# A change to a kernel

A Trainium2 kernel in raw Bass. Each change is traced through the code before it is run; then its result is given, and at the end why.

## The inputs

From the reference program:

~~~python
kernel_name = 'mk_flamingo_gated_d1_seqx_r8_78bc29'
~~~

The reference program's inputs, by name, type and shape:

~~~text
x: float32 [4, 512, 128]
ctx_768: float32 [4, 77, 96]
g_xattn: float32 [1]
g_ffn: float32 [1]
L0_xattn_Wq: float32 [128, 512]
L0_xattn_Wk: float32 [96, 512]
L0_xattn_Wv: float32 [96, 512]
L0_xattn_Wo: float32 [512, 128]
L0_xattn_bo: float32 [128]
L0_ffn_Wr: float32 [128, 8]
L0_ffn_W1: float32 [8, 128, 512]
L0_ffn_b1: float32 [8, 512]
L0_ffn_W2: float32 [8, 512, 128]
L0_ffn_b2: float32 [8, 128]
~~~

## The kernel

This version passes the check below. Parts that the changes do not touch are left out, as marked.

~~~python
from contextlib import ExitStack
import concourse.bass as bass
from concourse import mybir
F32 = mybir.dt.float32
BF16 = mybir.dt.bfloat16
I32 = mybir.dt.int32
ALU = mybir.AluOpType
ACT = mybir.ActivationFunctionType
AX = mybir.AxisListType.X
P = 128
EPS = 1e-5
def flamingo_block(nc, x, ctx_t, g_xattn, g_ffn, Wq_t, Wk_t, Wv_t, Wo, bo, Wr, W1b1, W2, b2, out):
    B, S, D = x.shape
    C, _, L = ctx_t.shape
    INNER = Wq_t.shape[0]
    DH = 64
    H = INNER // DH
    E, F, _ = W2.shape
    assert W1b1.shape == (E, P, F + F // P)
    T = B * S // P
    NPAIR = T // 2
    PAIRS_PER_BATCH = S // P // 2
    HC = INNER // P
    HPC = P // DH
    FC = F // P
    HL = H * L
    HALF = HL // 2
    NCH = -(-HL // P)
    LASTC = HL - (NCH - 1) * P
    BL = B * L
    SCALE = float(DH) ** -0.5
    NTOK = B * S
    REGION = NTOK
    NJ = T + E - 1
    ROW = D + 4
    MEAN, RSTD, GATE, TOKEN = D, D + 1, D + 2, D + 3
    NW = 6
    DROP = float(2 * NTOK)
# ... lines 39 to 42 left out
    scratch = nc.dram_tensor("expert_rows", [E * REGION, ROW], F32, kind="Internal").ap()
    with ExitStack() as es:
        def sb(name, shape, dt=F32):
            return es.enter_context(nc.sbuf_tensor(name, shape, dt))
        def sem(name):
            return es.enter_context(nc.semaphore(name))
# ... lines 49 to 54 left out
        vo = sb("vo", [C, H, D])
        A = sb("A", [P, B * HL])
        vwT = sb("vwT", [P, B, HL])
        vw = sb("vw", [P, B, NCH, D])
        wr_sb = sb("wr_sb", [P, E])
        w2_sb = sb("w2_sb", [P, E * FC * D])
        b2_bc = sb("b2_bc", [P, E * D])
        gates = sb("gates", [P, 2])
        tg = sb("tg", [P, 2])
# ... lines 64 to 88 left out
        rows = sb("rows", [P, T, ROW])
# ... lines 90 to 99 left out
        first_max = sb("first_max", [P, 2])
        onehot = sb("onehot", [P, 2, E], BF16)
        running = sb("running", [P, T + 1, E], BF16)
        lexp = sb("lexp", [P, 2, E])
        lsum = sb("lsum", [P, 2])
        place = sb("place", [P, 2, E])
        place_i = sb("place_i", [P, 2], I32)
        payload = sb("payload", [P, 2, ROW])
        cnt = sb("cnt", [P, E])
        above = sb("above", [P, E, T])
        ntiles = sb("ntiles", [P, E])
        cum_in = sb("cum_in", [P, E])
        deltas = sb("deltas", [P, 3, E - 1])
        passed = sb("passed", [P, NJ, E - 1])
# ... lines 114 to 137 left out
        BOUNDED = "the plan keeps every tile inside its expert's region and experts between 0 and E - 1"
        bank = es.enter_context(nc.psum_tensor("bank", [P, 8, 512], F32))
        PT0, PT1, ATT, MISC = 4, 5, 6, 7
        ctx_in, wq_in, wk_in, wv_in, wo_in = (sem(n) for n in ("ctx_in", "wq_in", "wk_in", "wv_in", "wo_in"))
        x_in = [sem(f"x_in{b}") for b in range(B)]
        gates_in, wr_in, bo_in, b2_in, w2_in = (sem(n) for n in ("gates_in", "wr_in", "bo_in", "b2_in", "w2_in"))
        pads_out, bias_row_in = sem("pads_out"), sem("bias_row_in")
        def sems(*names):
            return [sem(n) for n in names]
        def sem2(name):
            return [sem(f"{name}{s}") for s in range(2)]
        def semk(name):
            return [sem(f"{name}{k}") for k in range(NW)]
        memsets, consts, setup_ready, setup_act, setup_dve, tanh_ready, bo4_ready, b2_scaled = sems(
            "memsets", "consts", "setup_ready", "setup_act", "setup_dve", "tanh_ready", "bo4_ready", "b2_scaled")
# ... lines 153 to 165 left out
        payload_ready = sem2("payload_ready")
# ... lines 167 to 170 left out
        h_ready, hbias_ready, hid_ready = semk("h_ready"), semk("hbias_ready"), semk("hid_ready")
        y_ready, ybias_ready, eout_ready, stored = semk("y_ready"), semk("ybias_ready"), semk("eout_ready"), semk("stored")
        HPB = H // HPC
        k_side = [("qk", i, i, ("dve", "act")[i % 2]) for i in range(HPC)]
        k_side += [("A", h, (2 + h) % 8, ("dve", "act")[h % 2]) for h in range(H)]
        v_side = [("vo", i, 4 + i, "dve") for i in range(HPC)]
        v_side += [("vwT", h, (ATT, MISC)[h % 2], "dve") for h in range(H)]
        v_side += [("vw", b, (ATT, MISC, PT0, PT1)[b % 4], ("dve", "act")[b % 2]) for b in range(B)]
        v_side += [("vw_last", 0, ATT, "dve")]
        groups = k_side + v_side
        def emptied(eng, n):
            who = groups[n][3]
            count = sum(1 for g in groups[:n + 1] if g[3] == who)
            eng.wait_ge(setup_act if who == "act" else setup_dve, count)
        def group(what, index):
            return next(n for n, g in enumerate(groups) if g[:2] == (what, index))
        LATE = group("vwT", 5)
        def last_in_bank(b, before):
            return max((n for n, g in enumerate(groups[:before]) if g[2] == b), default=None)
        def empty(eng, src_bank, what, i):
            act = eng is nc.scalar
            def copy(dst, src, scale=None):
                if act:
                    return nc.scalar.activation(dst, src, ACT.Copy, scale=1.0 if scale is None else scale)
                if scale is None:
                    return nc.vector.tensor_copy(dst, src)
                return nc.vector.tensor_scalar(dst, src, scale, None, ALU.mult)
# ... lines 198 to 209 left out
        def fixed_wait(eng):
            eng.wait_ge(consts, 1)
        def one(t, lo=0, hi=D):
            return lambda tensor: tensor[:, bass.ds(t, 1), lo:hi].rearrange("p o d -> p (o d)")
        LOOP = (4, NPAIR - 2)
        def pairs(eng, pair):
            for j in range(LOOP[0]):
                pair(j)
            with eng.Fori(*LOOP) as j:
                pair(j)
            pair(NPAIR - 2)
            pair(NPAIR - 1)
        def runs(j, lag=0, ahead=0):
            return not isinstance(j, int) or (j >= lag and j + ahead < NPAIR)
        def normalise_x(dve, p, first=False):
            if not first:
                dve.wait_ge(xT_ready, p)
            for i in range(2):
                step = nc.vector.tensor_scalar(xn[:, i, :], one(2 * p + i)(x_sb), one(2 * p + i, 0, 1)(mv1),
                                               rstd1[:, bass.ds(2 * p + i, 1)], ALU.subtract, ALU.mult)
            step.then_inc(xn_ready, 1)
        def copy_xT(dve, p):
            dve.wait_ge(xT_ready, p + 1)
            nc.vector.tensor_copy(xnT[:, :, :].rearrange("p i k -> p (i k)"), bank[:, MISC, 0:2 * P]).then_inc(xnT_ready, 1)
        def head_max(dve, p, s):
            dve.wait_ge(scores_ready[s], p + 1)
            nc.vector.tensor_reduce(negmax[:, s, :].rearrange("p (b h) -> p b h", b=2),
                                    bank[:, 2 * s:2 * s + 2, 0:HALF].rearrange("p b (h l) -> p b h l", l=L),
                                    AX, ALU.max, negate=True).then_inc(max_ready[s], 1)
        def invert_sums(dve, p, s):
            dve.wait_ge(exp_ready[s], p + 1)
            nc.vector.reciprocal(rsum[:, s, :], expsum[:, s, :]).then_inc(rsum_ready[s], 1)
        def residual(dve, p, s):
            dve.wait_ge(attn_ready[s], p + 1)
            nc.vector.tensor_tensor(one(2 * p + s)(rows), bank[:, ATT, 0:D], one(2 * p + s)(x_sb), ALU.add)\
                .then_inc(resid_ready[s], 1)
        def residual_stats(dve, p, s):
            fixed_wait(dve)
            dve.wait_ge(resid_ready[s], p + 1)
            nc.vector.bn_stats(stats2[:, s, :], one(2 * p + s)(rows)).then_inc(stats2_ready[s], 1)
        def aggregate_x2(dve, r):
            for i in range(2):
                fixed_wait(dve)
                dve.wait_ge(stats2_ready[i], r + 1)
                step = nc.vector.bn_aggr(mv2[:, i, :], stats2[:, i, :])
            step.then_inc(mv2_ready, 1)
        def normalise_x2(dve, r):
            dve.wait_ge(rstd2_ready, r + 1)
            for i in range(2):
                step = nc.vector.tensor_scalar(xn2[:, i, :], one(2 * r + i)(rows), mv2[:, i, 0:1], mv2[:, i, 1:2],
                                               ALU.subtract, ALU.mult)
            step.then_inc(xn2_ready, 1)
            nc.vector.tensor_copy(rows[:, bass.ds(2 * r, 2), MEAN:RSTD + 1], mv2[:, :, :]).then_inc(stats_in_rows, 1)
        def copy_x2T(dve, r):
            dve.wait_ge(x2T_ready, r + 1)
            nc.vector.tensor_copy(xn2T[:, :, :].rearrange("p i k -> p (i k)"), bank[:, MISC, 0:2 * P]).then_inc(xn2T_ready, 1)
        def by_expert(v):
            return v.unsqueeze(1).to_broadcast([P, 2, E])
        def by_token(v):
            return v.unsqueeze(2).to_broadcast([P, 2, E])
        def router_logits():
            return bank[:, MISC, 0:2 * E].rearrange("p (i e) -> p i e", i=2)
        def max_logit(dve, r):
            dve.wait_ge(logits_ready, r + 1)
            nc.vector.tensor_reduce(neg_lmax[:, :], router_logits(), AX, ALU.max, negate=True).then_inc(neg_lmax_ready, 1)
        def subtract_max(dve, r):
            dve.wait_ge(neg_lmax_ready, r + 1)
            if not (isinstance(r, int) and r < 1):
                dve.wait_ge(lexp_ready, r)
            nc.vector.tensor_tensor(below_max[:, :, :], router_logits(), by_token(neg_lmax[:, :]), ALU.add).then_inc(below_ready, 1)
        def mark_maxima(dve, r):
            dve.wait_ge(below_ready, r + 1)
            nc.vector.scalar_tensor_tensor(is_max[:, :, :], below_max[:, :, :], 0.0, by_expert(rev[:, :]),
                                           ALU.is_equal, ALU.mult).then_inc(marks_ready, 1)
        def first_maximum(dve, r):
            dve.wait_ge(marks_ready, r + 1)
            nc.vector.tensor_reduce(first_max[:, :], is_max[:, :, :], AX, ALU.max).then_inc(first_ready, 1)
        def mark_expert(dve, r):
            dve.wait_ge(first_ready, r + 1)
            nc.vector.tensor_tensor(onehot[:, :, :], by_expert(rev[:, :]), by_token(first_max[:, :]), ALU.is_equal)\
                .then_inc(onehot_ready, 1)
        def count_tokens(dve, r, i):
            dve.wait_ge(running_ready[0], r + 1) if i else dve.wait_ge(onehot_ready, r + 1)
            nc.vector.tensor_tensor(one(2 * r + i + 1, 0, E)(running), one(2 * r + i, 0, E)(running),
                                    onehot[:, i, :], ALU.add).then_inc(running_ready[i], 1)
        def own_rank(dve, r, b=MISC):
            dve.wait_ge(rank_ready, r + 1)
            nc.vector.tensor_tensor(place[:, :, :], bank[:, b, 0:2 * E].rearrange("p (i e) -> p i e", i=2),
                                    onehot[:, :, :], ALU.mult).then_inc(rank_read, 1)
        def sum_exps(dve, r):
            dve.wait_ge(lexp_ready, r + 1)
            nc.vector.reduce_sum(lsum[:, :], lexp[:, :, :], AX).then_inc(lsum_ready, 1)
        def gate(dve, r):
            dve.wait_ge(lsum_ready, r + 1)
            nc.vector.reciprocal(rows[:, bass.ds(2 * r, 2), GATE:GATE + 1], lsum[:, :].unsqueeze(2)).then_inc(gate_ready, 1)
        def send_payload(dve, r, i):
            if not (isinstance(r, int) and r < 1):
                dve.wait_ge(scattered[i], 16 * r)
            dve.wait_ge(rank_read, r + 1)
            nc.vector.tensor_reduce(place_i[:, i:i + 1], place[:, i, :], AX, ALU.max)
            dve.wait_ge(gate_ready, r + 1)
            dve.wait_ge(stats_in_rows, r + 1)
            nc.vector.tensor_copy(payload[:, i, :], one(2 * r + i, 0, ROW)(rows)).then_inc(payload_ready[i], 1)
        def slots(eng, slot, table=None, lag=0):
            def three(j, k, q, n=3):
                at = [None] * n
                skip = lag if isinstance(j, int) and j < lag else 0
                if table is not None:
                    _, at[skip:] = nc.values_load_multi_w_load_instructions(
                        table[0:1, bass.ds(j + skip - lag, n - skip)], engines=[eng.engine], min_val=0,
                        max_val=table_end[table.name], skip_runtime_bounds_check_because=BOUNDED)
                for i in range(n):
                    slot(j + i, (k + i) % NW, q + (k + i) // NW, at[i])
            def peeled(lo, hi):
                for j in range(lo, hi, 3):
                    three(j, j % NW, j // NW, min(3, hi - j))
            peeled(0, NW + 1)
            with eng.Fori(1, (NJ - 4) // NW) as q:
                for k in range(1, NW + 1, 3):
                    three(NW * q + k, k, q)
            peeled((NJ - 4) // NW * NW + 1, NJ)
        block = es.enter_context(nc.Block())
        @block.sync
        def _(sp):
# ... lines 334 to 342 left out
            for e in range(E):
                sp.dma_start(scratch[e * REGION:e * REGION + P, :], pad[:, :]).then_inc(pads_out, 16)
            sp.wait_ge(bo4_ready, 1)
            sp.dma_start(vw[LASTC:LASTC + 1, :, NCH - 1, :], bo4[:, :, :]).then_inc(bias_row_in, 16)
            sp.dma_start(b2_bc[:, :], b2.rearrange("(o e) d -> o (e d)", o=1).partition_broadcast(P)).then_inc(b2_in, 16)
            sp.dma_start(w2_sb[:, :].rearrange("p (e c d) -> p e c d", e=E, c=FC),
                         W2.rearrange("e (c p) d -> p e c d", p=P)).then_inc(w2_in, 16)
            def where(j, what, n):
                _, at = nc.values_load_multi_w_load_instructions(
                    where_i[0:1, what:what + 1, bass.ds(j, n)].rearrange("p o n -> p (o n)"), engines=[sp.engine],
                    min_val=0, max_val=(E * REGION - P, (E - 1) * P)[what], skip_runtime_bounds_check_because=BOUNDED)
                return at
            def load_w1(k, at):
                sp.dma_start(w1_sb[:, k, :], W1b1.rearrange("e p f -> (e p) f")[bass.ds(at, P), :]).then_inc(w1_in[k], 16)
            def load_rows(k, at):
                sp.dma_start(erows[:, k, :], scratch[bass.ds(at, P), :]).then_inc(erows_in[k], 16)
            def load_three(j, k, q, n=3):
                w1_at, rows_at = where(j, 1, n), where(j, 0, n)
                for i in range(n):
                    sp.wait_ge(hbias_ready[k + i], q)
                    load_w1(k + i, w1_at[i])
                    sp.wait_ge(eout_ready[k + i], q)
                    load_rows(k + i, rows_at[i])
# ... lines 366 to 382 left out
        def _(pool):
            nc.gpsimd.memset(ones_bf[:, :], 1.0).then_inc(memsets, 1)
            nc.gpsimd.memset(ident[:, :], 0.0).then_inc(memsets, 1)
            nc.gpsimd.memset(tri[:, :], 1.0).then_inc(memsets, 1)
            nc.gpsimd.memset(region_at[:, :], 0.0).then_inc(memsets, 1)
            nc.gpsimd.memset(pad[:, :], 0.0).then_inc(memsets, 1)
            nc.gpsimd.memset(minus_half[:, :], -0.5).then_inc(consts, 1)
            nc.gpsimd.memset(eps[:, :], EPS).then_inc(consts, 1)
            pool.wait_ge(memsets, 4)
            nc.gpsimd.affine_select(out=ident[:, :], in_=ident[:, :], compare_op=ALU.not_equal, fill=1.0,
                                    base=0, pattern=[[-1, P]], channel_multiplier=1).then_inc(consts, 1)
            nc.gpsimd.affine_select(out=tri[:, :], in_=tri[:, :], compare_op=ALU.is_gt, fill=0.0,
                                    base=0, pattern=[[1, P]], channel_multiplier=-1).then_inc(consts, 1)
            def count_up(dst, step, n, base=0, per_partition=0):
                nc.gpsimd.iota(dst, [[step, n]], base=base, channel_multiplier=per_partition,
                               allow_small_or_imprecise_dtypes=True).then_inc(consts, 1)
# ... lines 399 to 404 left out
            count_up(rows[:, :, TOKEN:TOKEN + 1].rearrange("p t o -> p (t o)"), P, T, per_partition=1)
            nc.gpsimd.memset(ones8[:, :], 1.0).then_inc(consts, 1)
            nc.gpsimd.memset(running[:, 0, :], 0.0).then_inc(consts, 1)
            nc.gpsimd.memset(probs[:, :, HL:HL + 1], 1.0).then_inc(consts, 1)
            pool.wait_ge(consts, CONSTS)
            for n, (lo, hi) in enumerate(((0, S // P), (S // P, T))):
                pool.wait_ge(var1_ready, n + 1)
                nc.gpsimd.tensor_tensor(rstd1[:, lo:hi], rstd1[:, lo:hi], minus_half[:, lo:hi], ALU.pow).then_inc(rstd1_ready, 1)
            def normalise(p, s):
                pool.wait_ge(rsum_ready[s], p + 1)
                v = probs[:, s, 0:HL].rearrange("p (h l) -> p h l", h=H)
                nc.gpsimd.tensor_tensor(v, v, rsum[:, s, :].unsqueeze(2).to_broadcast([P, H, L]), ALU.mult)\
                    .then_inc(probs_ready[s], 1)
            def invert_std(r):
                pool.wait_ge(mv2_ready, r + 1)
                nc.gpsimd.tensor_tensor(var2[:, :].unsqueeze(2), mv2[:, :, 1:2], eps[:, :].unsqueeze(2), ALU.add)\
                    .then_inc(var2_ready, 1)
                pool.wait_ge(var2_ready, r + 1)
                nc.gpsimd.tensor_tensor(mv2[:, :, 1:2], var2[:, :].unsqueeze(2), minus_half[:, 0:2].unsqueeze(2), ALU.pow)\
                    .then_inc(rstd2_ready, 1)
            def scatter(i, placed):
                fixed_wait(pool)
                pool.wait_ge(payload_ready[i], placed)
                nc.gpsimd.indirect_dma_start(scratch, bass.IndirectOffsetOnAxis(place_i[:, i:i + 1], 0),
                                             payload[:, i, :], None,
                                             bounds_check=E * REGION - 1, oob_is_err=False)\
                    .then_inc(scattered[i], 16)
            def pair(j, placed):
                normalise(j, 0)
                if runs(j, lag=3):
                    scatter(0, placed)
                normalise(j, 1)
                if runs(j, lag=1):
                    invert_std(j - 1)
                if runs(j, lag=3):
                    scatter(1, placed)
            pool.wait_ge(pads_out, 16 * E)
            for j in range(LOOP[0]):
                pair(j, j - 2)
            with pool.Fori(LOOP[0] - 2, LOOP[1] - 2) as placed:
                pair(placed + 2, placed)
            pair(NPAIR - 2, NPAIR - 4)
            pair(NPAIR - 1, NPAIR - 3)
            scatter(0, NPAIR - 2)
            scatter(1, NPAIR - 2)
            invert_std(NPAIR - 1)
            for placed in (NPAIR - 1, NPAIR):
                for i in range(2):
                    scatter(i, placed)
            def store(k, uses):
                fixed_wait(pool)
                pool.wait_ge(eout_ready[k], uses)
                nc.gpsimd.indirect_dma_start(out_rows, bass.IndirectOffsetOnAxis(token_i[:, k:k + 1], 0),
                                             eout[:, k, :], None, bounds_check=NTOK - 1, oob_is_err=False)\
                    .then_inc(stored[k], 16)
# ... lines 460 to 464 left out
            for k in range(NW):
                pool.wait_ge(stored[k], 16 * len(range(k, NJ, NW)))
        @block.scalar
        def _(act):
            act.dma_start(wqT[:, :, :], Wq_t.rearrange("(c p) d -> p c d", p=P)).then_inc(wq_in, 16)
            act.dma_start(gates[:, 0:1], g_xattn.rearrange("(o g) -> o g", o=1).partition_broadcast(P)).then_inc(gates_in, 16)
            act.dma_start(gates[:, 1:2], g_ffn.rearrange("(o g) -> o g", o=1).partition_broadcast(P)).then_inc(gates_in, 16)
            act.dma_start(bo_row[:, :], bo.rearrange("(o d) -> o d", o=1)).then_inc(bo_in, 16)
            act.dma_start(wr_sb[:, :], Wr).then_inc(wr_in, 16)
            act.wait_ge(gates_in, 32)
            nc.scalar.activation(tg[:, :], gates[:, :], ACT.Tanh).then_inc(tanh_ready, 1)
            def exps(p, s):
                act.wait_ge(max_ready[s], p + 1)
                if not (isinstance(p, int) and p < 1):
                    act.wait_ge(pT_ready[s], p)
                for h in range(H):
                    src = bank[:, 2 * s + h // (H // 2), (h % (H // 2)) * L:(h % (H // 2) + 1) * L]
                    step = nc.scalar.activation(probs[:, s, h * L:(h + 1) * L], src, ACT.Exp,
                                                bias=negmax[:, s, h:h + 1], accum_out=expsum[:, s, h:h + 1])
                step.then_inc(exp_ready[s], 1)
            def copy_probsT(p, s):
                act.wait_ge(pT_ready[s], p + 1)
                nc.scalar.activation(probsT[:, s, 0:NCH - 1, :].rearrange("p c k -> p (c k)"),
                                     bank[:, PT0, :], ACT.Copy)
                nc.scalar.activation(probsT[0:LASTC + 1, s, NCH - 1, :], bank[0:LASTC + 1, PT1, 0:P], ACT.Copy)\
                    .then_inc(probsT_ready[s], 1)
            def router_exps(r):
                act.wait_ge(below_ready, r + 1)
                if not (isinstance(r, int) and r < 1):
                    act.wait_ge(lsum_ready, r)
                nc.scalar.activation(lexp[:, :, :].rearrange("p i e -> p (i e)"),
                                     below_max[:, :, :].rearrange("p i e -> p (i e)"), ACT.Exp).then_inc(lexp_ready, 1)
            def pair(j):
                exps(j, 1)
                copy_probsT(j, 0)
                if runs(j, ahead=1):
                    exps(j + 1, 0)
                if runs(j, lag=2):
                    router_exps(j - 2)
                if isinstance(j, int) and j < 1:
                    act.wait_ge(b2_in, 16)
                    act.wait_ge(tanh_ready, 1)
                    nc.scalar.activation(b2_bc[:, :], b2_bc[:, :], ACT.Copy, scale=tg[:, 1:2]).then_inc(b2_scaled, 1)
                copy_probsT(j, 1)
                if isinstance(j, int) and j < 1:
                    empty_groups(LATE, len(groups))
            def empty_groups(lo, hi):
                for n in range(lo, hi):
                    what, i, b, who = groups[n]
                    if who == "act":
                        act.wait_ge(setup_ready, n + 1)
                        empty(nc.scalar, b, what, i).then_inc(setup_act, 1)
            empty_groups(0, LATE)
# ... lines 518 to 522 left out
            def copy_rowsT(k, uses):
                act.wait_ge(exT_psum[k], uses)
                if k < 2 and isinstance(uses, int) and uses < 2:
                    pass
                else:
                    act.wait_ge(h_ready[(k - 2) % NW], uses - (k < 2))
                nc.scalar.activation(exT[:, k % 2, :], bank[:, k % 2, 0:P], ACT.Copy).then_inc(exT_ready[k], 1)
            def gelu(k, uses):
                act.wait_ge(hbias_ready[k], uses)
                if not (k < 2 and isinstance(uses, int) and uses < 2):
                    act.wait_ge(y_ready[(k - 2) % NW], uses - (k < 2))
                nc.scalar.activation(hid[:, k % 2, :, :].rearrange("p c k -> p (c k)"),
                                     hbias[:, k % 2, :, :].rearrange("p c k -> p (c k)"), ACT.Gelu)\
                    .then_inc(hid_ready[k], 1)
            def slot(j, k, q, _):
                if not isinstance(j, int) or j + 2 < NJ:
                    copy_rowsT((k + 2) % NW, q + 1 + (k + 2) // NW)
                if not isinstance(j, int) or j + 1 < NJ:
                    gelu((k + 1) % NW, q + 1 + (k + 1) // NW)
# ... lines 542 to 546 left out
        def _(pe):
            def setup(lo, hi):
                for n in range(lo, hi):
                    what, i, b, _ = groups[n]
                    if (prev := last_in_bank(b, n)) is not None:
                        emptied(pe, prev)
                    if what in ("qk", "vo"):
                        pe.wait_ge(wk_in if what == "qk" else wv_in, 16)
                        pe.wait_ge(wq_in if what == "qk" else wo_in, 16)
                        w, m = (wkT, wqT) if what == "qk" else (wvT, wo_sb)
                        at = i * DH
                        for c in range(HC):
                            step = nc.tensor.matmul(bank[0:C, b, c * D:(c + 1) * D], w[at:at + DH, c, :], m[at:at + DH, c, :],
                                                    start=True, stop=True)
                    elif what in ("A", "vwT"):
                        emptied(pe, group("qk" if what == "A" else "vo", i % HPC))
                        pe.wait_ge(ctx_in, 16)
                        w = qk if what == "A" else vo
                        step = nc.tensor.matmul(bank[:, b, 0:BL], w[:, i % HPC * HPB + i // HPC, :], ctxT[:, :], start=True, stop=True)
                    elif what == "vw":
                        emptied(pe, group("vwT", H - 2))
                        emptied(pe, group("vwT", H - 1))
                        for c in range(NCH - 1):
                            step = nc.tensor.transpose(bank[:, b, c * P:(c + 1) * P], vwT[:, i, c * P:(c + 1) * P], ident[:, :])
                    else:
                        for k in range(B):
                            step = nc.tensor.transpose(bank[0:LASTC, b, k * P:(k + 1) * P], vwT[:, k, (NCH - 1) * P:HL], ident[:, :])
                    step.then_inc(setup_ready, 1)
            def transpose_x(p, guard=None):
                pe.wait_ge(xn_ready, p + 1)
                if guard is not None:
                    pe.wait_ge(*guard)
                for i in range(2):
                    step = nc.tensor.transpose(bank[:, MISC, i * P:(i + 1) * P], xn[:, i, :], ident[:, :])
                step.then_inc(xT_ready, 1)
            def scores(p, s):
                pe.wait_ge(xnT_ready, p + 1)
                if not (isinstance(p, int) and p < 1):
                    pe.wait_ge(exp_ready[s], p)
                for half in range(2):
                    step = nc.tensor.matmul(bank[:, 2 * s + half, 0:HALF], xnT[:, s, :],
                                            A[:, bass.ds(p // PAIRS_PER_BATCH * HL + half * HALF, HALF)],
                                            start=True, stop=True)
                step.then_inc(scores_ready[s], 1)
            def transpose_probs(p, s):
                pe.wait_ge(probs_ready[s], p + 1)
                if isinstance(p, int) and p < 2 and s == 0:
                    emptied(pe, last_in_bank(PT0, (LATE, len(groups))[p]))
                    emptied(pe, last_in_bank(PT1, (LATE, len(groups))[p]))
                if not (isinstance(p, int) and p < 1 and s == 0):
                    pe.wait_ge(probsT_ready[1 - s], p + s)
                for c in range(NCH - 1):
                    nc.tensor.transpose(bank[:, PT0, c * P:(c + 1) * P], probs[:, s, c * P:(c + 1) * P], ident[:, :])
                nc.tensor.transpose(bank[0:LASTC + 1, PT1, 0:P], probs[:, s, (NCH - 1) * P:HL + 1], ident[:, :])\
                    .then_inc(pT_ready[s], 1)
            def attend(p, s):
                pe.wait_ge(probsT_ready[s], p + 1)
                if isinstance(p, int) and p < 1 and s == 0:
                    pe.wait_ge(bias_row_in, 16)
                    emptied(pe, last_in_bank(ATT, len(groups)))
                    emptied(pe, len(groups) - 1)
                else:
                    pe.wait_ge(resid_ready[1 - s], p + s)
                for c in range(NCH):
                    k = P if c < NCH - 1 else LASTC + 1
                    step = nc.tensor.matmul(bank[:, ATT, 0:D], probsT[0:k, s, c, :],
                                            vw[0:k, bass.ds(p // PAIRS_PER_BATCH, 1), c, :].rearrange("p o d -> p (o d)"),
                                            start=c == 0, stop=c == NCH - 1)
                step.then_inc(attn_ready[s], 1)
            def transpose_x2(r, guard):
                pe.wait_ge(xn2_ready, r + 1)
                pe.wait_ge(*guard)
                for i in range(2):
                    step = nc.tensor.transpose(bank[:, MISC, i * P:(i + 1) * P], xn2[:, i, :], ident[:, :])
                step.then_inc(x2T_ready, 1)
            def router(r):
                pe.wait_ge(xn2T_ready, r + 1)
                pe.wait_ge(wr_in, 16)
                for i in range(2):
                    step = nc.tensor.matmul(bank[:, MISC, i * E:(i + 1) * E], xn2T[:, i, :], wr_sb[:, :], start=True, stop=True)
                step.then_inc(logits_ready, 1)
            def ranks(r, b=MISC):
                pe.wait_ge(onehot_ready, r + 1)
                pe.wait_ge(running_ready[0], r + 1)
                nc.tensor.matmul(bank[:, b, 0:2 * E], tri[:, :], onehot[:, :, :].rearrange("p i e -> p (i e)"),
                                 start=True, stop=False)
                nc.tensor.matmul(bank[:, b, 0:2 * E], ones_bf[:, :], region_at[:, :].unsqueeze(1).to_broadcast([P, 2, E]),
                                 start=False, stop=False)
                nc.tensor.matmul(bank[:, b, 0:2 * E], ones_bf[:, :],
                                 running[:, bass.ds(2 * r, 2), :].rearrange("p i e -> p (i e)"),
                                 start=False, stop=True).then_inc(rank_ready, 1)
            def pair(j):
                if runs(j, ahead=1):
                    scores(j + 1, 0)
                if runs(j, lag=2):
                    transpose_x2(j - 2, (rank_read, j - 2) if runs(j, lag=3) else (xnT_ready, j + 2))
                transpose_probs(j, 0)
                if runs(j, lag=1):
                    attend(j - 1, 1)
                if runs(j, lag=2):
                    router(j - 2)
                if runs(j, ahead=1):
                    scores(j + 1, 1)
                if runs(j, ahead=2):
                    if isinstance(j, int) and j < 1:
                        emptied(pe, last_in_bank(MISC, LATE))
                    transpose_x(j + 2, (below_ready, j - 1) if runs(j, lag=2) else (xnT_ready, j + 2))
                transpose_probs(j, 1)
                if isinstance(j, int) and j < 1:
                    pe.wait_ge(xnT_ready, 3)
                    setup(LATE, group("vw", 0))
                    pe.wait_ge(probsT_ready[1], 1)
                    setup(group("vw", 0), len(groups))
                attend(j, 0)
                if runs(j, lag=2):
                    if runs(j, ahead=2):
                        pe.wait_ge(xnT_ready, j + 3)
                    ranks(j - 2)
            def warm_up(n):
                for _ in range(n):
                    nc.tensor.matmul(bank[:, 0, :], ones_bf[:, :], ones_bf[:, :].unsqueeze(1).to_broadcast([P, 4, P]),
                                     start=True, stop=True)
# ... lines 669 to 674 left out
            setup(len(k_side), len(k_side) + 1)
            for b in range(4):
                emptied(pe, last_in_bank(b, len(k_side)))
            emptied(pe, group("A", H - 1))
            emptied(pe, group("A", H - 2))
            scores(0, 0)
            scores(0, 1)
            transpose_x(1, (xnT_ready, 1))
            setup(len(k_side) + 1, len(k_side) + HPC)
            pe.wait_ge(xnT_ready, 2)
            setup(len(k_side) + HPC, LATE)
            pairs(pe, pair)
            r = NPAIR - 1
            transpose_x2(r - 1, (rank_read, r - 1))
            attend(r, 1)
            router(r - 1)
            transpose_x2(r, (below_ready, r))
            ranks(r - 1, PT0)
            router(r)
            ranks(r)
            pe.wait_ge(running_ready[1], NPAIR)
            nc.tensor.matmul(bank[:, PT1, 0:E], ones_bf[:, :], running[:, T, :], start=True, stop=True).then_inc(cnt_ready, 1)
            warm_up(25)
            def transpose_rows(k, uses):
                pe.wait_ge(exn_ready[k], uses)
                if not (k < 2 and isinstance(uses, int) and uses < 2):
                    pe.wait_ge(exT_ready[(k - 2) % NW], uses - (k < 2))
                nc.tensor.transpose(bank[:, k % 2, 0:P], exn[:, k % 2, :], ident[:, :]).then_inc(exT_psum[k], 1)
            def hidden(k, uses):
                pe.wait_ge(exT_ready[k], uses)
                pe.wait_ge(w1_in[k], 16 * uses)
                if not (k < 2 and isinstance(uses, int) and uses < 2):
                    pe.wait_ge(hbias_ready[(k - 2) % NW], uses - (k < 2))
                for c in range(FC):
                    step = nc.tensor.matmul(bank[:, 2 + k % 2, c * P:(c + 1) * P], w1_sb[:, k, c * P:(c + 1) * P],
                                            exT[:, k % 2, :], start=True, stop=True)
                step.then_inc(h_ready[k], 1)
            def outputs(k, uses, w2_at):
                pe.wait_ge(hid_ready[k], uses)
                if not (k < 2 and isinstance(uses, int) and uses < 2):
                    pe.wait_ge(ybias_ready[(k - 2) % NW], uses - (k < 2))
                for c in range(FC):
                    step = nc.tensor.matmul(bank[:, 4 + k % 2, 0:D], hid[:, k % 2, c, :],
                                            w2_sb[:, bass.ds(w2_at + c * D, D)], start=c == 0, stop=c == FC - 1)
                step.then_inc(y_ready[k], 1)
# ... lines 720 to 724 left out
            def slot(j, k, q, w2_at):
                if not isinstance(j, int) or j + 2 < NJ:
                    transpose_rows((k + 2) % NW, q + 1 + (k + 2) // NW)
                if not isinstance(j, int) or j + 1 < NJ:
                    hidden((k + 1) % NW, q + 1 + (k + 1) // NW)
                outputs(k, q + 1, w2_at)
            slots(pe, slot, w2_at_i)
        @block.vector
        def _(dve):
            def statistics(t):
                nc.vector.bn_stats(stats1[:, t, :], x_sb[:, t, :]).then_inc(stats1_ready, 1)
            def aggregate(lo, hi):
                for t in range(lo, hi):
                    dve.wait_ge(stats1_ready, t + 1)
                    nc.vector.bn_aggr(mv1[:, t, :], stats1[:, t, :]).then_inc(mv1_ready, 1)
                dve.wait_ge(mv1_ready, hi)
                nc.vector.tensor_scalar(rstd1[:, lo:hi].unsqueeze(2), mv1[:, lo:hi, 1:2], EPS, None, ALU.add)\
                    .then_inc(var1_ready, 1)
            def empty_group(g):
                dve.wait_ge(setup_ready, g + 1)
                empty(nc.vector, groups[g][2], *groups[g][:2]).then_inc(setup_dve, 1)
            TB = S // P
            dve.wait_ge(x_in[0], 16)
# ... lines 748 to 757 left out
                if n >= 1 and n < B:
                    dve.wait_ge(x_in[n], 16)
                    for t in range(n * TB, (n + 1) * TB):
                        statistics(t)
            copy_xT(dve, 0)
            normalise_x(dve, 1)
            aggregate(TB, T)
            head_max(dve, 0, 0)
            copy_xT(dve, 1)
            empty_group(len(k_side))
            head_max(dve, 0, 1)
            dve.wait_ge(bo_in, 16)
            dve.wait_ge(tanh_ready, 1)
            nc.vector.tensor_scalar(bo4[:, :, :], bo_row[:, :].unsqueeze(1).to_broadcast([1, B, D]), tg[0:1, 0:1],
                                    None, ALU.mult).then_inc(bo4_ready, 1)
            for g in range(len(k_side) + 1, LATE):
                if g == group("vwT", 2):
                    invert_sums(dve, 0, 0)
                empty_group(g)
            dve.wait_ge(rstd1_ready, 2)
            dve.wait_ge(consts, CONSTS)
            def pair(j):
                if isinstance(j, int) and j < 1:
                    invert_sums(dve, j, 1)
                if runs(j, lag=1):
                    residual(dve, j - 1, 0)
                if runs(j, lag=3):
                    own_rank(dve, j - 3)
                if runs(j, lag=1):
                    residual_stats(dve, j - 1, 0)
                if runs(j, lag=3):
                    sum_exps(dve, j - 3)
                if runs(j, ahead=1):
                    head_max(dve, j + 1, 0)
                if runs(j, lag=3):
                    gate(dve, j - 3)
                    send_payload(dve, j - 3, 0)
                if not (isinstance(j, int) and j < 1):
                    invert_sums(dve, j, 1)
                if runs(j, lag=2):
                    copy_x2T(dve, j - 2)
                if runs(j, ahead=2):
                    normalise_x(dve, j + 2)
                if runs(j, lag=3):
                    send_payload(dve, j - 3, 1)
                if runs(j, lag=1):
                    residual(dve, j - 1, 1)
                if runs(j, lag=2):
                    max_logit(dve, j - 2)
                if runs(j, lag=1):
                    residual_stats(dve, j - 1, 1)
                if runs(j, lag=2):
                    subtract_max(dve, j - 2)
                if runs(j, lag=1):
                    aggregate_x2(dve, j - 1)
                if runs(j, lag=2):
                    mark_maxima(dve, j - 2)
                if runs(j, ahead=1):
                    head_max(dve, j + 1, 1)
                if runs(j, lag=2):
                    first_maximum(dve, j - 2)
                if runs(j, ahead=2):
                    copy_xT(dve, j + 2)
                if isinstance(j, int) and j < 1:
                    for g in range(LATE, len(groups)):
                        if groups[g][3] == "dve":
                            empty_group(g)
                if runs(j, ahead=1):
                    invert_sums(dve, j + 1, 0)
                if runs(j, lag=2):
                    mark_expert(dve, j - 2)
                    count_tokens(dve, j - 2, 0)
                    count_tokens(dve, j - 2, 1)
                if runs(j, lag=1):
                    normalise_x2(dve, j - 1)
# ... lines 833 to 863 left out
            mark_expert(dve, r)
            count_tokens(dve, r, 0)
            count_tokens(dve, r, 1)
            sum_exps(dve, r)
            own_rank(dve, r)
            gate(dve, r)
            send_payload(dve, r, 0)
            steps = [0]
            def plan(step):
                step.then_inc(plan_step, 1)
                steps[0] += 1
            def need():
                dve.wait_ge(plan_step, steps[0])
            dve.wait_ge(cnt_ready, 1)
            plan(nc.vector.tensor_tensor(above[:, :, :], bank[:, PT1, 0:E].unsqueeze(2).to_broadcast([P, E, T]),
                                         tile_edge[:, :].unsqueeze(1).to_broadcast([P, E, T]), ALU.is_gt))
            plan(nc.vector.tensor_copy(cnt[:, :], bank[:, PT1, 0:E]))
            send_payload(dve, r, 1)
            need()
            plan(nc.vector.reduce_sum(ntiles[:, :], above[:, :, :], AX))
            plan(nc.vector.tensor_copy(deltas[:, 0, :], ones8[:, 0:E - 1]))
            plan(nc.vector.tensor_tensor(deltas[:, 2, :], cnt[:, 1:E], cnt[:, 0:E - 1], ALU.subtract))
            need()
            plan(nc.vector.tensor_tensor_scan(cum_in[:, :], ones8[:, :], ntiles[:, :], 0.0, ALU.mult, ALU.add))
# ... lines 888 to 920 left out
            def normalise_rows(k, uses):
                dve.wait_ge(erows_in[k], 16 * uses)
                if not (k < 2 and isinstance(uses, int) and uses < 2):
                    dve.wait_ge(exT_psum[(k - 2) % NW], uses - (k < 2))
                nc.vector.tensor_scalar(exn[:, k % 2, :], erows[:, k, 0:D], erows[:, k, MEAN:MEAN + 1], erows[:, k, RSTD:RSTD + 1],
                                        ALU.subtract, ALU.mult).then_inc(exn_ready[k], 1)
            def add_b1(k, uses):
                dve.wait_ge(h_ready[k], uses)
                if not (k < 2 and isinstance(uses, int) and uses < 2):
                    dve.wait_ge(hid_ready[(k - 2) % NW], uses - (k < 2))
                nc.vector.tensor_tensor(hbias[:, k % 2, :, :], bank[:, 2 + k % 2, :].rearrange("p (c k) -> p c k", c=FC),
                                        w1_sb[:, k, F:F + FC].unsqueeze(2).to_broadcast([P, FC, P]),
                                        ALU.add).then_inc(hbias_ready[k], 1)
            def finish(j, k, uses, b2_at):
                if not (isinstance(uses, int) and uses < 2):
                    dve.wait_ge(stored[k], 16 * (uses - 1))
                nc.vector.tensor_scalar(token_i[:, k:k + 1], erows[:, k, TOKEN:TOKEN + 1], drop[:, bass.ds(j, 1)], None,
                                        ALU.add)
                dve.wait_ge(y_ready[k], uses)
                nc.vector.scalar_tensor_tensor(ybias[:, k % 2, :], bank[:, 4 + k % 2, 0:D], tg[:, 1:2],
                                               b2_bc[:, bass.ds(b2_at, D)], ALU.mult, ALU.add).then_inc(ybias_ready[k], 1)
                dve.wait_ge(ybias_ready[k], uses)
                nc.vector.scalar_tensor_tensor(eout[:, k, :], ybias[:, k % 2, :], erows[:, k, GATE:GATE + 1], erows[:, k, 0:D],
                                               ALU.mult, ALU.add).then_inc(eout_ready[k], 1)
            def slot(j, k, q, b2_at):
                whole = not isinstance(j, int)
                if whole or j >= 1:
                    finish(j - 1, (k - 1) % NW, q + 1 - (k < 1), b2_at)
                if whole or j + 3 < NJ:
                    normalise_rows((k + 3) % NW, q + 1 + (k + 3) // NW)
                if whole or j + 1 < NJ:
                    add_b1((k + 1) % NW, q + 1 + (k + 1) // NW)
# ... lines 953 to 961 left out
EXPERTS_PLANNED = 12
ROWS_PLANNED = 16
PLAN_STEPS = 23
CONSTS = 14
_INS = ['x', 'ctx_t', 'g_xattn', 'g_ffn', 'Wq_t', 'Wk_t', 'Wv_t', 'L0_xattn_Wo', 'L0_xattn_bo',
        'L0_ffn_Wr', 'W1b1', 'L0_ffn_W2', 'L0_ffn_b2']
_OUTS = [((4, 512, 128), 'float32')]
def kernel(**inputs):
# ... lines 970 to 982 left out
    for name in _INS:
        a = _np.ascontiguousarray(laid[name])
        arrays[f"in_{name}_dram"] = a
        args.append(nc.dram_tensor(f"in_{name}_dram", a.shape, _mybir.dt.from_np(a.dtype), kind="ExternalInput").ap())
    for i, (shape, dtype) in enumerate(_OUTS):
        dt = _mybir.dt.from_np(_np.dtype(dtype))
        args.append(nc.dram_tensor(f"out_{i}_dram", shape, dt, kind="ExternalOutput").ap())
# ... lines 990 to 994 left out
~~~

## The check

Each version is built for the chip and then run in the instruction-level simulator with its race detector on. The run must end, and the outputs must be finite and agree with the reference within bounds. A version can fail by a data race, a semaphore race, a deadlock, NaN or inf, wrong values, a read of memory that it has not written, or a refusal by the build. The simulator fills memory that was never written with NaN and refuses most reads of bytes that still belong to an earlier tile. The race detector takes semaphore waits and drains, with what follows from them, as order. Queue order serves between TensorE's matmuls and transposes, except in the row-tile case below; on another engine it does not order a compute instruction's write after an earlier compute instruction's read, whatever the distance. It also counts as data races, when nothing orders them, two engines on one PSUM bank and 32-partition quadrant, reads included; two matmuls from different row tiles of one tiling mode into one bank and quadrant; and two Pool instructions in which different Q7 cores both read or both write the same 16 partitions, the cores being counted from each operand's start partition. A wait on an engine's compute instruction covers its earlier compute instructions. Most reads of SBUF or PSUM bytes last written under another tensor's name are refused, padding included.

## Change 1, to the kernel above

~~~diff
--- before.py
+++ after.py
@@ -103,8 +103,9 @@
         lexp = sb("lexp", [P, 2, E])
         lsum = sb("lsum", [P, 2])
         place = sb("place", [P, 2, E])
-        place_i = sb("place_i", [P, 2], I32)
-        payload = sb("payload", [P, 2, ROW])
+        LAST = 2
+        place_i = sb("place_i", [P, LAST + 2], I32)
+        payload = sb("payload", [P, LAST + 2, ROW])
         cnt = sb("cnt", [P, E])
         above = sb("above", [P, E, T])
         ntiles = sb("ntiles", [P, E])
@@ -174,9 +175,9 @@
         k_side = [("qk", i, i, ("dve", "act")[i % 2]) for i in range(HPC)]
         k_side += [("A", h, (2 + h) % 8, ("dve", "act")[h % 2]) for h in range(H)]
         v_side = [("vo", i, 4 + i, "dve") for i in range(HPC)]
-        v_side += [("vwT", h, (ATT, MISC)[h % 2], "dve") for h in range(H)]
-        v_side += [("vw", b, (ATT, MISC, PT0, PT1)[b % 4], ("dve", "act")[b % 2]) for b in range(B)]
+        v_side += [("vwT", h, (PT0, PT1, ATT, MISC, PT0, MISC, ATT, MISC)[h], "dve") for h in range(H)]
         v_side += [("vw_last", 0, ATT, "dve")]
+        v_side += [("vw", b, (MISC, PT0, PT1, ATT)[b], ("dve", "act")[b % 2]) for b in range(B)]
         groups = k_side + v_side
         def emptied(eng, n):
             who = groups[n][3]
@@ -302,14 +303,14 @@
         def gate(dve, r):
             dve.wait_ge(lsum_ready, r + 1)
             nc.vector.reciprocal(rows[:, bass.ds(2 * r, 2), GATE:GATE + 1], lsum[:, :].unsqueeze(2)).then_inc(gate_ready, 1)
-        def send_payload(dve, r, i):
-            if not (isinstance(r, int) and r < 1):
+        def send_payload(dve, r, i, buf=0):
+            if not (isinstance(r, int) and r < 1 or buf == LAST):
                 dve.wait_ge(scattered[i], 16 * r)
             dve.wait_ge(rank_read, r + 1)
-            nc.vector.tensor_reduce(place_i[:, i:i + 1], place[:, i, :], AX, ALU.max)
+            nc.vector.tensor_reduce(place_i[:, buf + i:buf + i + 1], place[:, i, :], AX, ALU.max)
             dve.wait_ge(gate_ready, r + 1)
             dve.wait_ge(stats_in_rows, r + 1)
-            nc.vector.tensor_copy(payload[:, i, :], one(2 * r + i, 0, ROW)(rows)).then_inc(payload_ready[i], 1)
+            nc.vector.tensor_copy(payload[:, buf + i, :], one(2 * r + i, 0, ROW)(rows)).then_inc(payload_ready[i], 1)
         def slots(eng, slot, table=None, lag=0):
             def three(j, k, q, n=3):
                 at = [None] * n
@@ -422,11 +423,11 @@
                 pool.wait_ge(var2_ready, r + 1)
                 nc.gpsimd.tensor_tensor(mv2[:, :, 1:2], var2[:, :].unsqueeze(2), minus_half[:, 0:2].unsqueeze(2), ALU.pow)\
                     .then_inc(rstd2_ready, 1)
-            def scatter(i, placed):
+            def scatter(i, placed, buf=0):
                 fixed_wait(pool)
                 pool.wait_ge(payload_ready[i], placed)
-                nc.gpsimd.indirect_dma_start(scratch, bass.IndirectOffsetOnAxis(place_i[:, i:i + 1], 0),
-                                             payload[:, i, :], None,
+                nc.gpsimd.indirect_dma_start(scratch, bass.IndirectOffsetOnAxis(place_i[:, buf + i:buf + i + 1], 0),
+                                             payload[:, buf + i, :], None,
                                              bounds_check=E * REGION - 1, oob_is_err=False)\
                     .then_inc(scattered[i], 16)
             def pair(j, placed):
@@ -438,6 +439,11 @@
                     invert_std(j - 1)
                 if runs(j, lag=3):
                     scatter(1, placed)
+                if isinstance(j, int) and j == 1:
+                    pool.wait_ge(b2_in, 16)
+                    pool.wait_ge(tanh_ready, 1)
+                    nc.gpsimd.tensor_tensor(b2_bc[:, :], b2_bc[:, :], tg[:, 1:2].to_broadcast([P, E * D]), ALU.mult)\
+                        .then_inc(b2_scaled, 1)
             pool.wait_ge(pads_out, 16 * E)
             for j in range(LOOP[0]):
                 pair(j, j - 2)
@@ -446,11 +452,12 @@
             pair(NPAIR - 2, NPAIR - 4)
             pair(NPAIR - 1, NPAIR - 3)
             scatter(0, NPAIR - 2)
+            invert_std(NPAIR - 1)
             scatter(1, NPAIR - 2)
-            invert_std(NPAIR - 1)
-            for placed in (NPAIR - 1, NPAIR):
-                for i in range(2):
-                    scatter(i, placed)
+            for i in range(2):
+                scatter(i, NPAIR - 1)
+            for i in range(2):
+                scatter(i, NPAIR, LAST)
             def store(k, uses):
                 fixed_wait(pool)
                 pool.wait_ge(eout_ready[k], uses)
@@ -501,10 +508,6 @@
                     exps(j + 1, 0)
                 if runs(j, lag=2):
                     router_exps(j - 2)
-                if isinstance(j, int) and j < 1:
-                    act.wait_ge(b2_in, 16)
-                    act.wait_ge(tanh_ready, 1)
-                    nc.scalar.activation(b2_bc[:, :], b2_bc[:, :], ACT.Copy, scale=tg[:, 1:2]).then_inc(b2_scaled, 1)
                 copy_probsT(j, 1)
                 if isinstance(j, int) and j < 1:
                     empty_groups(LATE, len(groups))
@@ -604,9 +607,13 @@
                 if isinstance(p, int) and p < 1 and s == 0:
                     pe.wait_ge(bias_row_in, 16)
                     emptied(pe, last_in_bank(ATT, len(groups)))
-                    emptied(pe, len(groups) - 1)
+                    emptied(pe, group("vw_last", 0))
+                    emptied(pe, group("vw", 0))
                 else:
                     pe.wait_ge(resid_ready[1 - s], p + s)
+                if isinstance(p, int) and p == PAIRS_PER_BATCH and s == 0:
+                    emptied(pe, group("vw", B - 2))
+                    emptied(pe, group("vw", B - 1))
                 for c in range(NCH):
                     k = P if c < NCH - 1 else LASTC + 1
                     step = nc.tensor.matmul(bank[:, ATT, 0:D], probsT[0:k, s, c, :],
@@ -654,9 +661,9 @@
                 transpose_probs(j, 1)
                 if isinstance(j, int) and j < 1:
                     pe.wait_ge(xnT_ready, 3)
-                    setup(LATE, group("vw", 0))
+                    setup(LATE, group("vw", 1))
                     pe.wait_ge(probsT_ready[1], 1)
-                    setup(group("vw", 0), len(groups))
+                    setup(group("vw", 1), len(groups))
                 attend(j, 0)
                 if runs(j, lag=2):
                     if runs(j, ahead=2):
@@ -678,11 +685,13 @@
             emptied(pe, group("A", H - 1))
             emptied(pe, group("A", H - 2))
             scores(0, 0)
+            setup(len(k_side) + 1, len(k_side) + HPC)
             scores(0, 1)
             transpose_x(1, (xnT_ready, 1))
-            setup(len(k_side) + 1, len(k_side) + HPC)
+            in_misc = group("vwT", 3)
+            setup(len(k_side) + HPC, in_misc)
             pe.wait_ge(xnT_ready, 2)
-            setup(len(k_side) + HPC, LATE)
+            setup(in_misc, LATE)
             pairs(pe, pair)
             r = NPAIR - 1
             transpose_x2(r - 1, (rank_read, r - 1))
@@ -761,24 +770,24 @@
                         statistics(t)
             copy_xT(dve, 0)
             normalise_x(dve, 1)
+            vo = len(k_side)
+            dve.wait_ge(tanh_ready, 1)
+            empty_group(vo)
+            head_max(dve, 0, 0)
+            empty_group(vo + 1)
             aggregate(TB, T)
-            head_max(dve, 0, 0)
             copy_xT(dve, 1)
-            empty_group(len(k_side))
             head_max(dve, 0, 1)
+            for g in range(vo + HPC, LATE):
+                empty_group(g)
+                if g == vo + HPC + 2:
+                    invert_sums(dve, 0, 0)
             dve.wait_ge(bo_in, 16)
-            dve.wait_ge(tanh_ready, 1)
             nc.vector.tensor_scalar(bo4[:, :, :], bo_row[:, :].unsqueeze(1).to_broadcast([1, B, D]), tg[0:1, 0:1],
                                     None, ALU.mult).then_inc(bo4_ready, 1)
-            for g in range(len(k_side) + 1, LATE):
-                if g == group("vwT", 2):
-                    invert_sums(dve, 0, 0)
-                empty_group(g)
             dve.wait_ge(rstd1_ready, 2)
             dve.wait_ge(consts, CONSTS)
             def pair(j):
-                if isinstance(j, int) and j < 1:
-                    invert_sums(dve, j, 1)
                 if runs(j, lag=1):
                     residual(dve, j - 1, 0)
                 if runs(j, lag=3):
@@ -792,8 +801,7 @@
                 if runs(j, lag=3):
                     gate(dve, j - 3)
                     send_payload(dve, j - 3, 0)
-                if not (isinstance(j, int) and j < 1):
-                    invert_sums(dve, j, 1)
+                invert_sums(dve, j, 1)
                 if runs(j, lag=2):
                     copy_x2T(dve, j - 2)
                 if runs(j, ahead=2):
@@ -867,7 +875,7 @@
             sum_exps(dve, r)
             own_rank(dve, r)
             gate(dve, r)
-            send_payload(dve, r, 0)
+            send_payload(dve, r, 0, LAST)
             steps = [0]
             def plan(step):
                 step.then_inc(plan_step, 1)
@@ -878,7 +886,7 @@
             plan(nc.vector.tensor_tensor(above[:, :, :], bank[:, PT1, 0:E].unsqueeze(2).to_broadcast([P, E, T]),
                                          tile_edge[:, :].unsqueeze(1).to_broadcast([P, E, T]), ALU.is_gt))
             plan(nc.vector.tensor_copy(cnt[:, :], bank[:, PT1, 0:E]))
-            send_payload(dve, r, 1)
+            send_payload(dve, r, 1, LAST)
             need()
             plan(nc.vector.reduce_sum(ntiles[:, :], above[:, :, :], AX))
             plan(nc.vector.tensor_copy(deltas[:, 0, :], ones8[:, 0:E - 1]))
~~~

### Trace

1. Hunks in order.
- `place_i`, `payload`: widened from 2 to 4 slots, with `LAST = 2`.
- `v_side`: the banks of `vwT` change; `vw_last` moves ahead of the `vw` groups; the banks of `vw` change.
- `send_payload`, `scatter`: gain `buf`; the `scattered` wait is skipped for `LAST`.
- Pool `pair`: scales `b2_bc` at `j == 1`; the ACT version and its two waits go.
- Pool tail: `invert_std` moves ahead of one scatter, and the last two scatters use `LAST`.
- PE `attend`: waits for `vw_last` and `vw` 0, then at `p == PAIRS_PER_BATCH` for the last two `vw`.
- PE setup: the splits move to `vw` 1 and `vwT` 3, and `vo` 1 moves between the scores.
- DVE prologue: reordered; bo4 comes later, and `vo` becomes a local integer.
- DVE `pair`: `invert_sums(j, 1)` now has one place.
- DVE tail: `LAST` is passed twice.

2. Sizes. Output `(4, 512, 128)` gives B=4, S=512, D=128, T=16, NPAIR=8, PAIRS_PER_BATCH=2. The eight-entry `vwT` tuple indexed by `h` fits H=8, so INNER=512, HC=4, HPC=2, HPB=4. `copy_probsT` pairs `(NCH-1)*P` columns with a 512-wide bank, so NCH=5 and HL lies between 513 and 639. `vw_last` therefore reads `vwT` columns 512 to HL.

3. Group numbers: `qk` 0-1, `A` 2-9, `vo` 10-11, `vwT` 12-19, `vw_last` 20, `vw` 21-24. LATE=17 (`vwT` 5). Banks of `vwT`: PT0, PT1, ATT, MISC, PT0, MISC, ATT, MISC. PE issues 10; 11; 12-14; 15-16; then 17-21 and 22-24 in pair 0. That is numeric order, so `setup_ready` at n+1 still means group n. DVE empties 10, 11, 12-16, then 17, 18, 19, 20, 21, 23; ACT empties 22 and 24. The counts in `emptied` agree with those orders.

4. `place_i`, `payload`. Can pair 7 overwrite a live slot? It writes `buf + i` = 2 and 3, which no other pair writes, and `scatter(i, NPAIR, LAST)` waits `payload_ready[i]` ≥ 8, incremented by the copy into that slot. Pairs 0-6 keep slots 0 and 1 with the wait at 16*r. The increments to `scattered` are unchanged in number. Growth is about 1 KiB a partition. Closed.

5. Pool `b2_bc`. Operands are SBUF fp32, starting at partition 0, with a per-partition broadcast, so no core reaches another's partitions. The bytes come from the `b2_in` DMA and from ACT's tanh; both are waited for. Could it deadlock? SP issues the b2 DMA after `bo4_ready`, and DVE makes bo4 before its pair 0, after `vwT` 4 and `invert_sums(0, 0)`. Neither needs Pool's pair 1. Closed.

6. The removed `act.wait_ge(tanh_ready, 1)`. Do ACT's `vw` copies read `tg`? Lines 198-209 are left out. Even if they do, ACT's group 22 waits `setup_ready` 23, PE reached that through `emptied` on `vwT` groups, and DVE emptied those after its own `tanh_ready` wait. Ordered through the chain either way.

7. DVE prologue for deadlock. `vo` 0 is issued by PE before `scores(0, 0)`; `head_max(0, 0)` needs that score; `vo` 1 follows on PE; `copy_xT(1)` needs `transpose_x(1)`, whose `xn_ready` 2 comes from the earlier `normalise_x(1)`. PE's `vwT` 3 in MISC waits `xnT_ready` 2, so the transposed x has been read. `vwT` 4 in PT0 waits for `vwT` 0. In pair 0, `invert_sums(0, 1)` follows `head_max(1, 0)`, which needs only `scores(1, 0)`, issued first. No cycle. The local `vo` integer belongs to the vector function, while `empty` and PE use the outer tensor.

8. PE pair 0, `setup(LATE, group("vw", 1))`, groups 17-21 by hand.
- 17 (`vwT` 5, MISC) waits for 15.
- 18 (`vwT` 6, ATT) waits for 14.
- 19 (`vwT` 7, MISC) waits for 17.
- 20 (`vw_last`, ATT): `last_in_bank(ATT, 20)` is 18, so it waits for `vwT` 6.
- 21 (`vw` 0, MISC) waits for 19, and explicitly for `vwT` H-2 and H-1.

9. Is group 20 protected for its operand? Its branch is only `for k in range(B): step = nc.tensor.transpose(bank[0:LASTC, b, k * P:(k + 1) * P], vwT[:, k, (NCH - 1) * P:HL], ident[:, :])`. No `emptied` stands there. Before the change `vw_last` came after the `vw` groups, whose branch waits `emptied(pe, group("vwT", H - 1))`; PE's queue carried that wait to it. Now the first such wait is in group 21, after it.

10. Who writes those columns? Heads lie at `h * L` in `probs`, and `vwT` must match it for `attend`, so head 7 occupies 7L to 8L = HL. The body of `empty` is left out, but the last chunk, ending at HL, contains head 7 for any L giving HL in 513-639. DVE writes those bytes when emptying group 19.

11. Semaphore values. DVE has five groups on the k side (`qk` 0 and the four even A), then `vo` 6-7, `vwT` 0-7 as 8-15. Group 20 waits `setup_dve` ≥ 14; head 7's copy raises it to 15. Could another wait on PE's queue stand for 15? Before group 20 PE waits `xnT_ready` 3, from `copy_xT(2)`, which DVE issues before groups 17-19. `setup_ready` orders PE before DVE, the wrong direction. Nothing orders DVE's write of head 7 before PE's read.

12. Timing. When the count reaches 14, DVE has finished `vwT` 6 and has head 7's copy next, while PE may already start the transposes. The read can meet bytes still unwritten, giving NaN as a further consequence, but the unordered pair exists on every schedule. A cross-engine dependency needs a semaphore, as the Trainium skill's architecture page says of engines running in parallel.

13. Remaining places. `attend(0, 0)` waits for `vw` 3 (ATT), `vw_last`, `vw` 0 and the bias row; `attend(2, 0)` waits for `vw` 2 and 3, whose ACT count covers `vw` 1. `transpose_probs(1, 0)` waits for `vw` 1 and 2 in PT0 and PT1; `setup` of `vw` 1 follows `probsT_ready[1]` ≥ 1. MISC after `vw` 0 is next used after `attend(0, 0)`. All closed.

14. Forecast: the one fault is `vw_last` reading head 7 of `vwT` on PE with no order after DVE's copy. The race detector should report it as a data race; a NaN from unwritten bytes is the alternative face of the same fault.

Verdict before the run: it fails with a data race (chance of passing: 4 in 100).

### Result

The version failed with a data race.

~~~text
RaceCondition: Single-core race (core 0)
WRITE(vwT) without proper synchronization with prior op READ(vwT) which is PE instruction #71, but this WRITE is only synchronized with PE instructions through #70.
Prior Instruction I-1117 :  PE Matmult wait:S[setup_dve]>=14 out=[dt.float32@bank_set+3072:[[4096, 104], [1, 128]]] in=[dt.float32@ident_set:[[128, 128], [1, 128]], dt.float32@vwT_set+512:[[2464, 128], [1, 104]]] start_tensor_calc=True stop_tensor_calc=True is_transpose=True tile_size=(128, 128) tile_position=(0, 0) 
Current Instruction I-2418 : DVE TensorCopy wait:S[setup_ready]>=20 out=[dt.float32@vwT_set+539:[[2464, 128], [616, 4], [1, 77]]] in=[dt.float32@bank_set+3584:[[4096, 128], [1, 308]]]  update:S[setup_dve]++1
~~~

## Trying a fix

Steps 9 to 11 found this fault. The PE read is group 20's transpose of 104 columns from `vwT` 512, waiting `setup_dve` >= 14; the DVE write is head 7's copy at 539 = 7 * 77, waiting `setup_ready` >= 20. The `vw_last` branch needs `setup_dve` >= 15.

~~~diff
--- before.py
+++ after.py
@@ -573,4 +573,5 @@
                             step = nc.tensor.transpose(bank[:, b, c * P:(c + 1) * P], vwT[:, i, c * P:(c + 1) * P], ident[:, :])
                     else:
+                        emptied(pe, group("vwT", H - 1))
                         for k in range(B):
                             step = nc.tensor.transpose(bank[0:LASTC, b, k * P:(k + 1) * P], vwT[:, k, (NCH - 1) * P:HL], ident[:, :])
~~~

The new wait counts 5 + 2 + 8 = 15 DVE copies, so all four transposes follow head 7's copy. It cannot deadlock by itself: that copy needs only `setup_ready` 20, which PE's group 19 supplies before it waits. Group 21 already waited for 15, and no semaphore increment changes. The remaining risk is a second fault that the first hid, in the reordered prologue or the moved `b2_bc` scaling; the trace's closed steps make it small. Chance of passing: 90 in 100.

The patched version passed the check.

The run confirms that waiting for `setup_dve` 15 before the four `vw_last` transposes orders them, and the check found no second fault behind the first; the patched version was not run on a chip. It cures the fault. It gives up only the overlap of those transposes with head 7's copy, and group 21 waited for 15 anyway. The change's other hunks stay, none of them proven alone.

## Why change 1 failed

In the passing kernel the `vw` groups came first, and their `emptied(pe, group("vwT", H - 1))` stood earlier on PE's queue, so it covered `vw_last` too. The change put `vw_last` ahead of that wait, and the message names the pair left unordered. The deciding rule is in the Trainium skill's architecture overview: engines run in parallel and only semaphores order them. A chip could therefore transpose `vwT` before head 7 arrives (not run).

The trace in hindsight. Steps 9 and 11 decided it, and they hold. The run of the patched version bears them out: that one wait was enough for a pass.

Step 10 is false where it says the last chunk "contains head 7 for any L giving HL in 513-639". For L of 65 to 73 head 7 begins below column 512, so the chunk holds only its end. At the real L = 77 all of head 7 lies inside.

The first message settles what steps 2 and 10 left open: HL, and where `empty` writes. Step 6 also met the left-out body of `empty`, but its argument holds either way. The NaN in step 12 is not shown by either run.

To carry over. When a group is moved earlier on an engine's queue, check whether an operand wait it relied on stands in the branch of a group it now precedes; a wait for the output bank need not cover the last writer of the operand.
